# First layer norm split into four tile pairs across VectorE and ScalarE, with its transposes, counts and constant loads rearranged

A Trainium2 kernel in raw Bass, reviewed for correctness before it was run.

## The reference

~~~python
import numpy as np
import jax
import jax.numpy as jnp
def _softmax(x, axis=-1):
    return jax.nn.softmax(x, axis=axis)
def _gelu(x):
    return jax.nn.gelu(x, approximate=True)
def _silu(x):
    return jax.nn.silu(x)
def _sigmoid(x):
    return jax.nn.sigmoid(x)
def _layernorm(x, axis=-1, eps=1e-05):
    m = jnp.mean(x, axis=axis, keepdims=True)
    v = jnp.var(x, axis=axis, keepdims=True)
    return (x - m) / jnp.sqrt(v + eps)
def _scatter_add(tgt, idx, src, axis=0):
    return tgt.at[idx].add(src)
def _segment_sum(src, seg, n):
    return jax.ops.segment_sum(src, seg, n)
kernel_name = 'mk_macaron_d1_jaxref_r8_ae27de'
def setup_inputs(seed: int=0):
    np.random.seed(seed)
    _w = jnp.asarray
    def _L0_attn_setup():
        import math
        import jax, jax.numpy as jnp
        import numpy as np
        NUM_HEADS = 32
        HIDDEN = 512
        HEAD_DIM = HIDDEN // NUM_HEADS
        NEG_INF = -1e+30
        def _alibi_slopes(n: int) -> jnp.ndarray:
            cp2 = 2 ** math.floor(math.log2(n))
            base = 2.0 ** (-2.0 ** (-(math.log2(cp2) - 3)))
            slopes = base ** np.arange(1, cp2 + 1, dtype=np.float64)
            if cp2 != n:
                extra_base = 2.0 ** (-2.0 ** (-(math.log2(2 * cp2) - 3)))
                rem = min(cp2, n - cp2)
                extra = extra_base ** np.arange(1, 1 + 2 * rem, 2, dtype=np.float64)
                slopes = np.concatenate([slopes, extra])
            return jnp.asarray(slopes, dtype=jnp.float32)
        key = jax.random.key(seed)
        k1, k2, k3 = jax.random.split(key, 3)
        B, S = (2, 256)
        hidden_states = jax.random.normal(k1, (B, S, HIDDEN), dtype=jnp.float32)
        Wqkv = jax.random.normal(k2, (HIDDEN, NUM_HEADS * HEAD_DIM + 2 * HEAD_DIM), dtype=jnp.float32) * 0.02
        Wo = jax.random.normal(k3, (HIDDEN, HIDDEN), dtype=jnp.float32) * 0.02
        return {'hidden_states': hidden_states, 'Wqkv': Wqkv, 'Wo': Wo}
    _L0_attn_in = _L0_attn_setup()
    def _L0_ffn_setup():
        import jax, jax.numpy as jnp
        import numpy as np
        DIM = 512
        INTER = 128
        E = 16
        GROUPS = 4
        LIM = 2
        K = 2
        SHARED_INTER = 2 * INTER
        SCALE = 1.0
        key = jax.random.key(seed)
        ks = jax.random.split(key, 16)
        def n(k, shape, s=0.02):
            return jax.random.normal(k, shape, jnp.float32) * s
        return {'x': jax.random.normal(ks[0], (1, 256, DIM), jnp.float32), 'router_w': n(ks[1], (DIM, E)), 'router_b': n(ks[2], (E,)), 'router_bias': n(ks[3], (E,), 1.0), 'ew1': n(ks[4], (E, DIM, INTER)), 'eb1': n(ks[5], (E, INTER)), 'ew2': n(ks[6], (E, DIM, INTER)), 'eb2': n(ks[7], (E, INTER)), 'ew3': n(ks[8], (E, INTER, DIM)), 'eb3': n(ks[9], (E, DIM)), 'sw1': n(ks[10], (DIM, SHARED_INTER)), 'sb1': n(ks[11], (SHARED_INTER,)), 'sw2': n(ks[12], (DIM, SHARED_INTER)), 'sb2': n(ks[13], (SHARED_INTER,)), 'sw3': n(ks[14], (SHARED_INTER, DIM)), 'sb3': n(ks[15], (DIM,))}
    _L0_ffn_in = _L0_ffn_setup()
    _d = {'L0_attn_hidden_states': _L0_attn_in['hidden_states'], 'L0_attn_Wqkv': _L0_attn_in['Wqkv'], 'L0_attn_Wo': _L0_attn_in['Wo'], 'L0_ffn_router_w': _L0_ffn_in['router_w'], 'L0_ffn_router_b': _L0_ffn_in['router_b'], 'L0_ffn_router_bias': _L0_ffn_in['router_bias'], 'L0_ffn_ew1': _L0_ffn_in['ew1'], 'L0_ffn_eb1': _L0_ffn_in['eb1'], 'L0_ffn_ew2': _L0_ffn_in['ew2'], 'L0_ffn_eb2': _L0_ffn_in['eb2'], 'L0_ffn_ew3': _L0_ffn_in['ew3'], 'L0_ffn_eb3': _L0_ffn_in['eb3'], 'L0_ffn_sw1': _L0_ffn_in['sw1'], 'L0_ffn_sb1': _L0_ffn_in['sb1'], 'L0_ffn_sw2': _L0_ffn_in['sw2'], 'L0_ffn_sb2': _L0_ffn_in['sb2'], 'L0_ffn_sw3': _L0_ffn_in['sw3'], 'L0_ffn_sb3': _L0_ffn_in['sb3']}
    _x0 = _d['L0_attn_hidden_states']
    _d['L0_attn_hidden_states'] = jax.random.normal(jax.random.fold_in(jax.random.key(seed), 1), (4, 256, 512), dtype=_x0.dtype)
    del _x0
    return _d
def reference(L0_attn_hidden_states, L0_attn_Wqkv, L0_attn_Wo, L0_ffn_router_w, L0_ffn_router_b, L0_ffn_router_bias, L0_ffn_ew1, L0_ffn_eb1, L0_ffn_ew2, L0_ffn_eb2, L0_ffn_ew3, L0_ffn_eb3, L0_ffn_sw1, L0_ffn_sb1, L0_ffn_sw2, L0_ffn_sb2, L0_ffn_sw3, L0_ffn_sb3):
    def _L0_attn_ref(hidden_states, Wqkv, Wo):
        import math
        import jax, jax.numpy as jnp
        import numpy as np
        NUM_HEADS = 32
        HIDDEN = 512
        HEAD_DIM = HIDDEN // NUM_HEADS
        NEG_INF = -1e+30
        def _alibi_slopes(n: int) -> jnp.ndarray:
            cp2 = 2 ** math.floor(math.log2(n))
            base = 2.0 ** (-2.0 ** (-(math.log2(cp2) - 3)))
            slopes = base ** np.arange(1, cp2 + 1, dtype=np.float64)
            if cp2 != n:
                extra_base = 2.0 ** (-2.0 ** (-(math.log2(2 * cp2) - 3)))
                rem = min(cp2, n - cp2)
                extra = extra_base ** np.arange(1, 1 + 2 * rem, 2, dtype=np.float64)
                slopes = np.concatenate([slopes, extra])
            return jnp.asarray(slopes, dtype=jnp.float32)
        B, S, H = hidden_states.shape
        nH, d = (NUM_HEADS, HEAD_DIM)
        scale = d ** (-0.5)
        qkv = hidden_states @ Wqkv
        q = qkv[..., :nH * d].reshape(B, S, nH, d)
        k = qkv[..., nH * d:nH * d + d]
        v = qkv[..., nH * d + d:]
        scores = jnp.einsum('bqhd,bkd->bhqk', q, k) * scale
        pos_q = jnp.arange(S)[:, None]
        pos_k = jnp.arange(S)[None, :]
        slopes = _alibi_slopes(nH)
        alibi = slopes[:, None, None] * (pos_k - pos_q).astype(jnp.float32)
        causal = pos_k <= pos_q
        scores = jnp.where(causal[None, None], scores + alibi[None], NEG_INF)
        probs = jax.nn.softmax(scores, axis=-1)
        attn = jnp.einsum('bhqk,bkd->bqhd', probs, v).reshape(B, S, H)
        return attn @ Wo
    def _L0_ffn_ref(x, router_w, router_b, router_bias, ew1, eb1, ew2, eb2, ew3, eb3, sw1, sb1, sw2, sb2, sw3, sb3):
        import jax, jax.numpy as jnp
        import numpy as np
        DIM = 512
        INTER = 128
        E = 16
        GROUPS = 4
        LIM = 2
        K = 2
        SHARED_INTER = 2 * INTER
        SCALE = 1.0
        shape = x.shape
        xt = x.reshape(-1, DIM)
        T = xt.shape[0]
        logits = xt @ router_w + router_b
        scores = jax.nn.softmax(logits.astype(jnp.float32), axis=-1) + router_bias
        g = scores.reshape(T, GROUPS, E // GROUPS)
        _, gidx = jax.lax.top_k(g.max(axis=-1), LIM)
        keep = jnp.zeros((T, GROUPS), bool).at[jnp.arange(T)[:, None], gidx].set(True)
        masked = jnp.where(keep[:, :, None], g, -jnp.inf).reshape(T, E)
        _, idx = jax.lax.top_k(masked, K)
        vals = (jnp.take_along_axis(scores, idx, axis=1) * SCALE).astype(x.dtype)
        gate = jnp.zeros((T, E), x.dtype).at[jnp.arange(T)[:, None], idx].add(vals)
        def step(y, p):
            w1, b1, w2, b2, w3, b3, ge = p
            h = jax.nn.silu(xt @ w1 + b1) * (xt @ w2 + b2)
            return (y + ge[:, None] * (h @ w3 + b3), None)
        y, _ = jax.lax.scan(step, jnp.zeros_like(xt), (ew1, eb1, ew2, eb2, ew3, eb3, gate.T))
        z = jax.nn.silu(xt @ sw1 + sb1) * (xt @ sw2 + sb2) @ sw3 + sb3
        return (y + z).reshape(shape)
    x = L0_attn_hidden_states
    x = x + 0.5 * _L0_ffn_ref(_layernorm(x, axis=-1), L0_ffn_router_w, L0_ffn_router_b, L0_ffn_router_bias, L0_ffn_ew1, L0_ffn_eb1, L0_ffn_ew2, L0_ffn_eb2, L0_ffn_ew3, L0_ffn_eb3, L0_ffn_sw1, L0_ffn_sb1, L0_ffn_sw2, L0_ffn_sb2, L0_ffn_sw3, L0_ffn_sb3)
    x = x + _L0_attn_ref(_layernorm(x, axis=-1), L0_attn_Wqkv, L0_attn_Wo)
    x = x + 0.5 * _L0_ffn_ref(_layernorm(x, axis=-1), L0_ffn_router_w, L0_ffn_router_b, L0_ffn_router_bias, L0_ffn_ew1, L0_ffn_eb1, L0_ffn_ew2, L0_ffn_eb2, L0_ffn_ew3, L0_ffn_eb3, L0_ffn_sw1, L0_ffn_sb1, L0_ffn_sw2, L0_ffn_sb2, L0_ffn_sw3, L0_ffn_sb3)
    return x
_drawn_inputs = setup_inputs
def setup_inputs(seed=0):
    import zlib
    import numpy as np
    out = dict(_drawn_inputs(seed))
    spreads = {}
    factors = {'L0_ffn_router_w': 8.0,
     'L0_ffn_router_b': 193.066,
     'L0_ffn_eb1': 8.0,
     'L0_ffn_eb2': 8.0,
     'L0_ffn_sb1': 33.816,
     'L0_ffn_sb2': 32.871,
     'L0_ffn_sb3': 2.842}
    for name, (base, spread) in spreads.items():
        noise = np.random.default_rng([zlib.crc32(name.encode()), seed]).standard_normal(out[name].shape)
        drawn = base * np.exp(spread * noise) if base else spread * noise
        out[name] = jnp.asarray(drawn.astype(out[name].dtype))
    for name, factor in factors.items():
        out[name] = (out[name] * factor).astype(out[name].dtype)
    return out
~~~

## The kernel before

This version passed the check below.

Parts that the change does not touch are left out, as marked.

~~~python
from contextlib import ExitStack
import numpy as np
import concourse.bass as bass
from concourse import mybir
from concourse.alu_op_type import AluOpType as ALU
F32 = mybir.dt.float32
BF16 = mybir.dt.bfloat16
I32 = mybir.dt.int32
U32 = mybir.dt.uint32
ACT = mybir.ActivationFunctionType
AX_X = mybir.AxisListType.X
ds = bass.ds
P = 128
BATCH, SEQ, DIM = 4, 256, 512
TOKENS = BATCH * SEQ
NT = TOKENS // P
KC = DIM // P
E, GROUPS, INTER = 16, 4, 128
SHARED = 256
CHOICES = 2
JOBS = CHOICES * TOKENS // P + E - 1
JOBS_LEAST = CHOICES * TOKENS // P
ROWS_Y = CHOICES * TOKENS
EG = 4
FIRST = 6
AHEAD = 2
LEAD = 5
LAST = LEAD
BIASED = 3
DVE_TURNED = (5, 7)
LN_AT = (None, None, 4, 3)
EARLY = 2
JP = 32
HEADS, HD = 32, 16
QT = SEQ // P
NEG = -1e30
EPS = 1e-5
QPART = (0, 0, 0, 1, 1, 2)
KPART = (0, 1, 2, 0, 1, 0)
STEP = 16
STEPS = P // STEP - 1
SPREAD = len(QPART)
R_REST = SPREAD * HD
R_MAX = R_REST + 6 + QT * STEPS
ROWS = R_MAX + 3
GPART = (0, 0, 0, 1, 1, 2)
EPART = (0, 1, 2, 0, 1, 0)
GROWS = len(GPART) * (E + 1)
C_ID, C_IOTA, C_PIDX, C_ROW, C_PART, C_END = 0, 128, 256, 257, 273, 275
B_UP, B_ONE, B_ID, B_MASK, B_SEL, B_END = 0, 128, 256, 384, 512, 1024
# ... lines 51 to 59 left out
def shape_constants():
# ... lines 61 to 87 left out
    rows_k = np.concatenate([np.tile(pos, (3, 1)), np.ones((3, SEQ)), step_k, np.ones((3, SEQ))])
    rows_k = np.repeat(rows_k[:, None, :], BATCH, 1).astype(np.float32)
    return {"const_f": const_f, "const_b": const_b, "rows_q": np.ascontiguousarray(rows_q), "rows_k": rows_k}
def build(nc, x_in, wqkv_in, wo_in, rw_in, rb_in, rbias_in, ew1, eb1, ew2, eb2, ew3, eb3,
          sw1, sb1, sw2, sb2, sw3, sb3, const_f, const_b, rows_q, rows_k, out):
    with ExitStack() as ctx:
        def sb(name, shape, dt=F32):
            return ctx.enter_context(nc.sbuf_tensor(name, shape, dt))
        sems = {}
        def sem(name):
            if name not in sems:
                sems[name] = ctx.enter_context(nc.semaphore(name))
            return sems[name]
        xn_dram = nc.dram_tensor("xn_dram", (TOKENS, DIM), F32).ap()
        y_dram = nc.dram_tensor("y_dram", (ROWS_Y, DIM), F32).ap()
        q_dram = nc.dram_tensor("q_dram", (BATCH, 3, DIM, SEQ), BF16).ap()
        k_dram = nc.dram_tensor("k_dram", (BATCH, HD, len(KPART), SEQ), BF16).ap()
        m_dram = nc.dram_tensor("m_dram", (2, 3, 2, HEADS, P), BF16).ap()
# ... lines 106 to 137 left out
        WORDS = 16672
        arena = sb("arena", [P, WORDS])
        used = {"ffn": 0, "att": 0}
        def view(kind, shape, dt=F32, at=None):
            n = int(np.prod(shape[1:]))
            words = n if dt != BF16 else (n + 1) // 2
# ... lines 144 to 231 left out
        ps = ctx.enter_context(nc.psum_tensor("ps", [P, 8, 512], F32))
        PS_GU, PS_HT, PS_Y, PS_XT, PS_MISC = 0, 2, 3, 5, 7
        ps_logit = ps[:, PS_MISC, 0:256].rearrange("p (c j e) -> p j c e", c=2, j=NT // 2)[:, :, :, 0:E]
        ps_rank = ps[:, PS_MISC, 256:384].rearrange("p (t e) -> p t e", e=E)
        ps_count = ps[:, PS_MISC, 384:384 + E]
        ps_list = ps[:, PS_MISC, 416:416 + 2 * JP]
        PS_ST, PS_S, PS_O, PS_A = 0, 4, 6, 7
        def z_bank(t):
            return PS_HT if t == 7 else PS_Y + t % 2
        def bc(ap, shape):
            return ap.to_broadcast(shape)
        e3f = xgT[0:GROWS, 0].rearrange("p c q -> p (c q)")
        e3t = xgT[0:GROWS, 1].rearrange("p c q -> p (c q)")
        block = ctx.enter_context(nc.Block())
        LN = ((range(0, NT // 2), range(NT // 2, NT)), tuple(range(QT * b, QT * (b + 1)) for b in range(BATCH)))
        ITEMS = (0, 1, None, 2, 3)
        K_RUNS = ((0, 3), (3, 2), (5, 1))
        FIRST_COUNTS = ((1, 2),) * 8 + ((2, 2),) * 2
        def first_heads(b, n):
            i = len(ITEMS) * (b - 2) + n
            at = sum(c for counts in FIRST_COUNTS[:i] for c in counts)
            half = at + FIRST_COUNTS[i][0]
            return range(at, half), range(half, half + FIRST_COUNTS[i][1])
        def xa_bank(b, t):
            return PS_S + t if b < 2 else PS_S
        def turned(b, half):
            return ps[0:HEADS, PS_S, 0:P] if (b, half) == (0, 0) else ps[0:HEADS, PS_O, SEQ:SEQ + P]
        def inverse_bank(b, half):
            return PS_S if (b + 2, half) == (BATCH, 1) else PS_A
        def at_bank(b, t):
            return PS_S + 1 - t if b + 2 == BATCH else PS_O if b + 1 == BATCH and t == 1 else PS_A
        Q_INS = (16 * (len(QPART) + 1), 16 * len(QPART))
        def experts_in(eng, e, part):
            w = (ew1, ew2)[part]
            eng.dma_start(w12[:, e:e + EG, :, part * INTER:(part + 1) * INTER].rearrange("p e c f -> p (e c) f"),
                          w[e:e + EG].rearrange("e (c p) f -> p (e c) f", p=P)).then_inc(sem(f"ew_in{e // EG}"), 16)
        def k_rows(eng, b):
            eng.dma_start(kT[0:R_REST, b], k_dram[b].rearrange("d r t -> (d r) t")).then_inc(sem(f"q_in{b % 2}0"), 16)
        def ffn_sp(f):
            for t in range(NT):
                nc.sync.wait_ge(sem("xn"), NT * f + t + 1)
                nc.sync.dma_start(xn_dram[t * P:(t + 1) * P, :], xn[:, t, :]).then_inc(sem("xn_out"), 16)
            if f == 1:
                nc.sync.wait_ge(sem("a_wo"), NT)
                nc.sync.dma_start(sw3s, sw3.rearrange("(c p) d -> p c d", p=P)).then_inc(sem("wo_in"), 16)
            if f == 0:
                for e in range(0, E, EG):
                    for part in range(2):
                        if e > 0:
                            experts_in(nc.sync, e, part)
                    nc.sync.dma_start(w3[:, e:e + EG, :], ew3[e:e + EG].rearrange("e p d -> p e d")).then_inc(sem(f"ew_in{e // EG}"), 16)
            if f == 0:
                nc.sync.dma_start(wkv, wqkv_in[:, DIM:].rearrange("(c p) n -> p c n", p=P)).then_inc(sem("wqkv_in"), 16)
            nc.sync.wait_ge(sem("jex"), f + 1)
            rest = nc.sync.value_load(jm[:], min_val=JOBS_LEAST // 2 - AHEAD, max_val=JOBS // 2 - AHEAD)
            outs = nc.sync.to_reg(16 * rest + 32)
            nc.sync.wait_ge(sem(f"y_out{f}_1"), outs)
            nc.sync.wait_ge(sem(f"y_out{f}_0"), outs)
            nc.sync.wait_ge(sem("y_end"), 16 * (f + 1))
            def y_rows(tiles):
                for t in tiles:
                    nc.sync.dma_start(yg[:, t], y_dram.rearrange("(c n) d -> n c d", c=CHOICES)[t * P:(t + 1) * P]).then_inc(sem(f"yg{t}"), 16)
            y_rows(range(4))
            if f == 0:
                nc.sync.dma_start(wq, wqkv_in[:, 0:DIM].rearrange("(c p) n -> p c n", p=P)).then_inc(sem("wqkv_in"), 16)
            nc.sync.wait_ge(sem("s_gu"), NT * f + NT - 2)
            y_rows(range(4, NT - 1))
            nc.sync.wait_ge(sem("s_gu"), NT * f + NT)
            y_rows((NT - 1,))
            if f == 0:
                nc.sync.wait_ge(sem("s_z"), NT)
                for g in range(2):
                    nc.sync.dma_start(wo[g::2], wo_in.rearrange("(c g p) n -> g p c n", g=2, p=P // 2)[g]).then_inc(sem("wo_in"), 16)
        def att_sp():
            sp = nc.sync
            def outs(b, items=range(len(ITEMS))):
                for n in items:
                    c = ITEMS[n]
                    sp.wait_ge(sem("parts"), len(ITEMS) * b + n + 1)
                    if c is None:
                        for at, count in K_RUNS:
                            sp.dma_start(k_dram[b, :, at:at + count], kp[:, 0:count]).then_inc(sem("k_out"), 16)
                    else:
                        sp.dma_start(q_dram[b, :, c * P:(c + 1) * P, :].rearrange("k p t -> p k t"), qp[:, :, c, :]).then_inc(sem(f"q_out{c}"), 16)
            def q_rows(b, first, last, of=range(len(QPART))):
                p = b % 2
                for c in range(first // 8, last // 8):
# ... lines 319 to 325 left out
                if first == 0:
                    sp.wait_ge(sem("k_out"), 16 * len(K_RUNS) * (b + 1))
                    k_rows(sp, b)
            def m_store(b, half):
# ... lines 330 to 395 left out
        def _(sp):
            for n in range(0, NT, 2):
                sp.dma_start(x[:, n:n + 2, :], x_in[n * P:(n + 2) * P, :].rearrange("(t p) d -> p t d", p=P)).then_inc(sem(f"x_in{n // 2}"), 16)
            sp.wait_ge(sem("pool_set"), 1)
            sp.dma_start(rw[:, :, 0:E], rw_in.rearrange("(c p) e -> p c e", p=P)).then_inc(sem("small_in"), 16)
            sp.dma_start(rbc[:, 0, :], rb_in.partition_broadcast(P)).then_inc(sem("small_in"), 16)
            sp.dma_start(rbc[:, 1, :], rbias_in.partition_broadcast(P)).then_inc(sem("small_in"), 16)
            sp.dma_start(shb[:, 0, :], sb1.rearrange("(c p) -> p c", p=P), allow_slow_non_contiguous=True).then_inc(sem("shb_in"), 16)
            sp.dma_start(shb[:, 1, :], sb2.rearrange("(c p) -> p c", p=P), allow_slow_non_contiguous=True).then_inc(sem("shb_in"), 16)
            for n in range(len(EPART)):
                sp.dma_start(e3f[n * E:(n + 1) * E, :], eb3).then_inc(sem("e3_in"), 16)
            sp.dma_start(e3f[len(EPART) * E:, :], sb3.partition_broadcast(len(EPART))).then_inc(sem("e3_in"), 16)
            sp.dma_start(eb[:, 0:INTER], eb1).then_inc(sem("bias_in"), 16)
            sp.dma_start(eb[:, INTER:], eb2).then_inc(sem("bias_in"), 16)
# ... lines 410 to 417 left out
        def bias_parts():
            pool = nc.gpsimd
            pool.wait_ge(sem("e3_in"), 16 * (len(EPART) + 1))
            pool.wait_ge(sem("cf_in"), 16)
            done = [0]
# ... lines 423 to 436 left out
                ins.then_inc(sem("gparts"), 1)
                pool.wait_ge(sem("gparts"), done[0])
            def part(n, count=1):
                return gparts[:, :, n * E:(n + count) * E].rearrange("p t (n e) -> p t n e", e=E)
            pool.wait_ge(sem("gate"), f + 1)
            for n in range(len(GPART)):
                pool.memset(gparts[:, :, len(GPART) * E + n], 1.0 if GPART[n] == 0 else 0.0)
            link(pool.tensor_copy(part(0, 3), bc(gate[:, :, None, :], [P, NT, 3, E])))
            link(pool.tensor_tensor(grest[:], gate[:], part(0)[:, :, 0, :], ALU.subtract))
            link(pool.tensor_copy(part(3, 2), bc(grest[:, :, None, :], [P, NT, 2, E])))
            link(pool.tensor_tensor(part(5)[:, :, 0, :], grest[:], part(3)[:, :, 0, :], ALU.subtract))
        def ln_rstd(f, n):
            nc.gpsimd.wait_ge(sem("var"), 2 * f + n + 1)
            at = slice(LN[f][n][0], LN[f][n][-1] + 1)
            nc.gpsimd.tensor_tensor(rstd[:, at], varE[:, at], neghalf[:, at], ALU.pow).then_inc(sem("rstd"), 1)
        def ffn_pool(f):
            pool = nc.gpsimd
            if f == 0:
                ln_rstd(0, 0)
                ln_rstd(0, 1)
                bias_parts()
            gate_parts(f)
            pool.wait_ge(sem("jex"), f + 1)
            rest = pool.value_load(jm[:], min_val=JOBS_LEAST // 2 - AHEAD, max_val=JOBS // 2 - AHEAD)
            pool.wait_ge(sem("xn_out"), 16 * NT * f + 16 * NT)
            pool.wait_ge(sem("list"), f + 1)
            def gather(j):
                if j >= 4:
                    pool.wait_ge(sem(f"xgt{f}"), j - 3 if j < 6 else j - 1)
                place, n = (xg_first[:, j - 2, :], j) if j in (2, 3) else (xg[:, j % 2, :], j % 2)
                pool.indirect_dma_start(place, None, xn_dram,
                                        bass.IndirectOffsetOnAxis(ap=listu[:, j:j + 1], axis=0)).then_inc(sem(f"xg{f}_{n}"), 16)
# ... lines 469 to 493 left out
        def att_rstd(b):
            nc.gpsimd.wait_ge(sem("a_var"), b + 1)
            nc.gpsimd.tensor_tensor(rstd[:, 2 * b:2 * b + 2], varE[:, 2 * b:2 * b + 2], neghalf[:, 0:2], ALU.pow).then_inc(sem("a_rstd"), 1)
        def att_pool():
            pool = nc.gpsimd
# ... lines 499 to 560 left out
                        maxima_parts(b + 1, 0)
                    if q == 2 and b >= 1 and more:
                        inverse_rest(b - 1)
                    if q == 3 and b >= 1 and more:
                        inverse_low()
                    if q == LN_AT[b]:
                        ln_rstd(1, b - 2)
            ln_rstd(1, 2)
            ln_rstd(1, 3)
        @block.gpsimd
        def _(pool):
            pool.memset(rw[:], 0.0).then_inc(sem("pool_set"), 1)
            pool.dma_start(cb[:], const_b).then_inc(sem("cb_in"), 16)
            pool.memset(neghalf[:], -0.5).then_inc(sem("pool_set"), 1)
            for g in range(1, E // EG):
                pool.memset(mark[:, g:g + 1], 0.0).then_inc(sem(f"ew_in{g}"), 1)
            pool.wait_ge(sem("pool_set"), 2)
            ffn_pool(0)
            att_pool()
            ffn_pool(1)
        def xn_bank(f, t):
            return (PS_XT if f == 0 else PS_S) + t % 2
        def xnT_copy(f, t):
            nc.scalar.wait_ge(sem("xt"), NT * f + t + 1)
            if f == 0 and t > DVE_TURNED[0]:
                nc.scalar.wait_ge(sem("xnT"), t)
            nc.scalar.copy(xnT[:, t].rearrange("p c q -> p (c q)"), ps[:, xn_bank(f, t), :]).then_inc(sem("xnT"), 1)
        def ffn_act(f):
            act = nc.scalar
            def shared_silu(t):
                act.wait_ge(sem("s_gu"), NT * f + t + 1)
                if f == 0 and t == 0:
                    act.wait_ge(sem("shb_in"), 32)
                act.activation(sg[:, t % 2, :], ps[:, PS_GU + t % 2, 0:SHARED], ACT.Silu, bias=shb[:, 0, t % 2:t % 2 + 1]).then_inc(sem("s_silu"), 1)
            if f == 1:
                shared_silu(0)
            for t in range(NT) if f == 0 else LN[1][-1]:
                if f == 1 or t not in DVE_TURNED:
                    xnT_copy(f, t)
            if f == 1:
                shared_silu(1)
            act.wait_ge(sem("lt"), f + 1)
            act.copy(lgT[:], ps[:, PS_XT, 0:2 * P]).then_inc(sem("lgT"), 1)
            act.wait_ge(sem("lg"), f + 1)
            act.activation(t16[:].rearrange("p t e -> p (t e)"), lg[:].rearrange("p t e -> p (t e)"), ACT.Exp).then_inc(sem("rexp"), 1)
            def shared(first, last):
                for t in range(first, last):
                    if t == 4 + f:
                        for n in range(2):
                            act.wait_ge(sem("gt"), 2 * f + n + 1)
                            act.copy(gateT[:, 4 * n:4 * n + 4, :].rearrange("e t q -> e (t q)"), ps[0:GROWS, PS_XT + n, :]).then_inc(sem("gateT"), 1)
                    if not (f == 1 and t < EARLY):
                        shared_silu(t)
# ... lines 614 to 627 left out
            def gather_copy(j, par):
                act.wait_ge(sem(f"xgt{f}"), j + 1)
                act.copy(xgT[:, par].rearrange("p c q -> p (c q)"), ps[:, PS_XT + par, :]).then_inc(sem(f"xgT{f}"), 1)
            def silu(j, par):
                act.wait_ge(sem(f"gu{f}"), j + 1)
                act.activation(sg[:, par, 0:INTER], ps[:, PS_GU + par, 0:P], ACT.Silu, bias=ebj[:, 0, ds(j, 1)]).then_inc(sem(f"silu{f}"), 1)
            def weights_copy(j, par, e):
                if not (type(j) is int and j < 2):
# ... lines 636 to 665 left out
        def att_act():
            act = nc.scalar
            def xa_copy(b, tiles):
                if b >= 2:
                    act.wait_ge(sem("a_q"), KC * (b - 1))
# ... lines 671 to 675 left out
            def item(b, n):
                c = ITEMS[n]
                if c is None:
                    act.wait_ge(sem("a_k"), b + 1)
                    if b >= 1:
                        act.wait_ge(sem("k_out"), 16 * len(K_RUNS) * b)
                        act.wait_ge(sem("a_v"), b)
                    act.mul(kp[:, 0, :], ps[0:HD, PS_A, 0:SEQ], HD ** -0.5)
# ... lines 684 to 712 left out
            def exps(n):
                if n == 0:
                    act.wait_ge(sem("a_q"), KC * BATCH)
                    act.wait_ge(sem("a_k"), BATCH)
                    act.wait_ge(sem("parts"), len(ITEMS) * BATCH)
                if n == 1:
                    for c in range(KC):
# ... lines 720 to 747 left out
                    if q == 2 and b >= 1 and b + 1 < BATCH:
                        inverse_high(b - 1)
            outputs(8 * BATCH - 1)
            for t in range(4):
                xnT_copy(1, t)
            xnT_copy(1, 4)
            xnT_copy(1, 5)
        @block.scalar
        def _(act):
            act.dma_start(cf[:], const_f).then_inc(sem("cf_in"), 16)
            act.wait_ge(sem("pool_set"), 2)
            act.copy(mark[:, 0:1], neghalf[:, 0:1])
            act.wait_ge(sem("x_in2"), 16)
            act.dma_start(sw12[:, :, 0:SHARED], sw1.rearrange("(c p) f -> p c f", p=P)).then_inc(sem("sw_in"), 16)
            act.dma_start(sw12[:, :, SHARED:], sw2.rearrange("(c p) f -> p c f", p=P)).then_inc(sem("sw_in"), 16)
            act.dma_start(sw3s[:], sw3.rearrange("(c p) d -> p c d", p=P)).then_inc(sem("sw_in"), 16)
            experts_in(act, 0, 0)
            ffn_act(0)
            att_act()
            ffn_act(1)
        def ln_sums(tiles):
            dve = nc.vector
            dve.wait_ge(sem(f"x_in{tiles[0] // 2}"), 16)
            for t in tiles:
                ins = dve.bn_stats(st[:, t, :], x[:, t, :])
            if tiles[-1] in (LN[0][0][-1], LN[0][1][-1]):
                ins.then_inc(sem("ln"), 1)
        def ln_stats(f, n):
            dve = nc.vector
            tiles = LN[f][n]
            if f == 0:
                dve.wait_ge(sem("ln"), 2 * n + 1)
            else:
                dve.wait_ge(sem("stats"), tiles[-1] + 1)
            for t in tiles:
                ins = dve.bn_aggr(mv[:, t, :], st[:, t, :])
            ins.then_inc(sem("ln"), 1)
            dve.wait_ge(sem("ln"), 2 * n + 2 if f == 0 else 5 + n)
            at = slice(tiles[0], tiles[-1] + 1)
            dve.tensor_scalar(varE[:, at], mv[:, at, 1], EPS, None, ALU.add).then_inc(sem("var"), 1)
        def ln_rows(f, t):
            dve = nc.vector
            dve.wait_ge(sem("rstd"), 2 * f + 1 + [t in tiles for tiles in LN[f]].index(True))
            dve.tensor_scalar(xn[:, t, :], x[:, t, :], mv[:, t, 0:1], rstd[:, t:t + 1],
                              ALU.subtract, ALU.mult).then_inc(sem("xn"), 1)
        def ffn_dve(f):
            dve = nc.vector
            count = [0]
            chain = sem(f"chain{f}")
            def link(ins):
                count[0] += 1
                ins.then_inc(chain, 1)
                dve.wait_ge(chain, count[0])
            def shared_h(t):
                dve.wait_ge(sem("s_silu"), NT * f + t + 1)
                if f == 0 and t == 0:
                    dve.wait_ge(sem("shb_in"), 32)
                if t >= 4:
                    dve.wait_ge(sem("s_z"), NT * f + 2 * (t // 2) - 2)
                dve.scalar_tensor_tensor(out=hidden[t // 2 % 2][:, t % 2, :], in0=ps[:, PS_GU + t % 2, SHARED:],
                                         scalar=shb[:, 1, t % 2:t % 2 + 1], in1=sg[:, t % 2, :],
                                         op0=ALU.add, op1=ALU.mult).then_inc(sem("s_h"), 1)
            if f == 0:
                ln_sums((0, 1))
                ln_sums((2, 3))
                ln_stats(0, 0)
                ln_sums((4, 5))
                ln_rows(0, 0)
                ln_rows(0, 1)
                ln_sums((6, 7))
                ln_stats(0, 1)
                for t in range(2, NT):
                    ln_rows(0, t)
                for t in DVE_TURNED:
                    dve.wait_ge(sem("xt"), t + 1)
                    dve.wait_ge(sem("xnT"), t)
                    dve.tensor_copy(xnT[:, t].rearrange("p c q -> p (c q)"), ps[:, xn_bank(0, t), :]).then_inc(sem("xnT"), 1)
            else:
                ln_stats(1, BATCH - 1)
                for t in LN[1][-1]:
                    ln_rows(1, t)
                shared_h(0)
                shared_h(1)
            def logits():
                if f == 0:
                    dve.wait_ge(sem("cf_in"), 16)
                    dve.wait_ge(sem("small_in"), 48)
                dve.wait_ge(sem("logit"), f + 1)
                link(dve.tensor_tensor(lg[:].rearrange("p (j c) e -> p j c e", c=2), ps_logit,
                                       bc(rbc[:, 0:1, None, :], [P, NT // 2, 2, E]), ALU.add))
                link(dve.tensor_reduce(red[:], lg[:], AX_X, ALU.max))
                dve.tensor_tensor(lg[:], lg[:], bc(red[:, :, None], [P, NT, E]), ALU.subtract).then_inc(sem("lg"), 1)
# ... lines 840 to 881 left out
            def weights_needed():
                link(dve.tensor_tensor(later[:], iota[0:1, EG:E:EG], bc(jexf[0:1, 4:5], [1, E // EG - 1]), ALU.is_le))
                dve.tensor_scalar(need[:], later[:], 48.0, 1.0, ALU.mult, ALU.add).then_inc(sem("need"), 1)
            def slots(between):
                dve.wait_ge(sem("rank"), f + 1)
# ... lines 887 to 922 left out
                dve.tensor_tensor(onehot_j[:, :, 1, :], onehot_j[:, :, 1, :], bc(cf[:, C_ROW:C_ROW + n, None], [P, n, JP]),
                                  ALU.mult).then_inc(sem("onehot"), 1)
            def token_list():
                dve.wait_ge(sem("listed"), f + 1)
# ... lines 927 to 931 left out
            def shared_x(t):
                dve.wait_ge(sem("s_z"), NT * f + t + 1)
                dve.scalar_tensor_tensor(out=x[:, t, :], in0=ps[:, z_bank(t), :], scalar=0.5, in1=x[:, t, :],
                                         op0=ALU.mult, op1=ALU.add).then_inc(sem("s_x"), 1)
            def pairs_x(t):
                dve.wait_ge(sem(f"yg{t}"), 16 * (f + 1))
# ... lines 938 to 943 left out
                dve.scalar_tensor_tensor(out=x[:, t, :], in0=yg[:, t, 1, :], scalar=hv[:, t, 1:2], in1=x[:, t, :],
                                         op0=ALU.mult, op1=ALU.add).then_inc(sem("comb"), 1)
            def biases_x(t):
                dve.wait_ge(sem("c"), BIASED * f + t + 1)
                dve.wait_ge(sem("s_x"), NT * f + t + 1)
                dve.scalar_tensor_tensor(out=x[:, t, :], in0=ps[:, PS_XT + t % 2, :], scalar=0.5, in1=x[:, t, :],
                                         op0=ALU.mult, op1=ALU.add).then_inc(sem("biased"), 1)
            logits()
            scores()
# ... lines 953 to 977 left out
            def gated(j, par):
                dve.wait_ge(sem(f"silu{f}"), j + 1)
                dve.scalar_tensor_tensor(out=hj[:, par, :], in0=ps[:, PS_GU + par, P:2 * P], scalar=ebj[:, 1, ds(j, 1)], in1=sg[:, par, 0:P],
                                         op0=ALU.add, op1=ALU.mult).then_inc(sem(f"h{f}"), 1)
            def rows_out(j, par, first=False):
                dve.wait_ge(sem(f"y{f}"), j + 1)
                if not first:
                    dve.wait_ge(sem(f"y_out{f}_{par}"), first_stores(j, par))
                dve.tensor_copy(ysb[:, par, :], ps[:, PS_Y + par, :]).then_inc(sem(f"y_sb{f}"), 1)
            def last_rows_out(j, par):
                dve.wait_ge(sem(f"y{f}"), j + 1)
                dve.tensor_copy(ysb[:, 2, :], ps[:, PS_Y + par, :]).then_inc(sem(f"y_sb{f}"), 1)
            def first_stores(j, par):
                return 8 * (j - par)
# ... lines 992 to 1046 left out
        def att_dve(pairs_x, shared_h, shared_x):
# ... lines 1048 to 1078 left out
            def invert_half(b, half):
# ... lines 1080 to 1083 left out
                at = sums[b % 2][:, half * P:(half + 1) * P]
                dve.reciprocal(at, at).then_inc(sem("a_inv"), 1)
            def split(b):
                link(dve.tensor_copy(inverse[:, 0], sums[b % 2]))
# ... lines 1088 to 1090 left out
            def normalise(b, half):
                dve.wait_ge(sem("inverted"), 2 * b + half + 1)
                two = aT[b % 2][:, 2 * half:2 * half + 2].rearrange("p c t -> p (c t)")
                dve.tensor_tensor(two, ps[:, inverse_bank(b, half), :], two, ALU.mult).then_inc(sem("normed"), 1)
            def normalise_last(c):
                p, b = KC * (BATCH - 1) + c, BATCH - 1
# ... lines 1097 to 1100 left out
                dve.wait_ge(sem("a_rec"), c + 1)
                dve.tensor_tensor(aT[b % 2][:, c, :], aT[b % 2][:, c, :], s, ALU.mult).then_inc(sem("normed_last"), 1)
            def residual(b, t):
                dve.wait_ge(sem("a_wo"), QT * b + t + 1)
                at = QT * b + t
                dve.tensor_tensor(x[:, at, :], ps[:, at_bank(b, t), :], x[:, at, :], ALU.add).then_inc(sem("att_x"), 1)
            def row_stats(t):
                dve.wait_ge(sem("att_x"), t + 1)
                dve.bn_stats(st[:, t, :], x[:, t, :]).then_inc(sem("stats"), 1)
            pairs_x(0)
            shared_h(7)
# ... lines 1112 to 1210 left out
            ln_rows(1, 4)
            ln_rows(1, 5)
            for t in range(QT):
                residual(BATCH - 1, t)
            for t in range(QT):
                row_stats(QT * (BATCH - 1) + t)
        @block.vector
        def _(dve):
            att_dve(*ffn_dve(0))
            ffn_dve(1)
        def xn_turn(f, t):
            pe = nc.tensor
            pe.wait_ge(sem("xn"), NT * f + t + 1)
            if t >= 2:
                pe.wait_ge(sem("xnT"), NT * f + t - 1)
            for c in range(KC):
                ins = pe.transpose(ps[:, xn_bank(f, t), c * P:(c + 1) * P], xn[:, t, c * P:(c + 1) * P], ident)
            ins.then_inc(sem("xt"), 1)
        def shared_up(f, t, parts=(0, 1)):
            pe = nc.tensor
            pair, half = t // 2, t % 2
            if t >= 2:
                pe.wait_ge(sem("s_h"), NT * f + t - 1)
            for part in parts:
                cols = slice(part * SHARED + half * P, part * SHARED + half * P + P)
                o = ps[:, PS_GU + half, part * SHARED:(part + 1) * SHARED].rearrange("p (t q) -> p t q", t=2)
                for c in range(KC):
                    ins = pe.matmul(o, sw12[:, c, cols], xnT[:, 2 * pair:2 * pair + 2, c, :], start=(c == 0), stop=(c == KC - 1))
            if 1 in parts:
                ins.then_inc(sem("s_gu"), 1)
        def ffn_pe(f):
            pe = nc.tensor
            if f == 0:
                for t in range(NT):
                    xn_turn(f, t)
            else:
                for t in LN[1][-1]:
                    xn_turn(f, t)
                shared_up(1, 1, (1,))
            pe.wait_ge(sem("xnT"), NT * f + NT)
            if f == 0:
                pe.wait_ge(sem("small_in"), 48)
            for c in range(KC):
                for j in range(NT // 2):
                    for t in range(2):
                        ins = pe.matmul(ps[32 * j:32 * j + 32, PS_XT, t * P:(t + 1) * P], rw[:, c, :], xnT[:, 2 * j + t, c, :],
                                        start=(c == 0 and t == 0), stop=(c == KC - 1), skip_group_check=True)
            ins.then_inc(sem("lt"), 1)
            def logits():
                pe.wait_ge(sem("lgT"), f + 1)
                for t in range(2):
                    ins = pe.transpose(ps[:, PS_MISC, t * P:(t + 1) * P], lgT[:, t * P:(t + 1) * P], ident)
                ins.then_inc(sem("logit"), 1)
            logits()
            if f == 0:
                pe.wait_ge(sem("sw_in"), 48)
                pe.wait_ge(sem("cb_in"), 16)
            def shared_down(t):
                pe.wait_ge(sem("s_h"), NT * f + 2 * (t // 2) + 2)
                if t >= 2:
                    pe.wait_ge(sem("s_x"), NT * f + t - 1)
                own = t >= BIASED
                for c in range(SHARED // P):
                    ins = pe.matmul(ps[:, z_bank(t), :], hidden[t // 2 % 2][:, c, t % 2 * P:(t % 2 + 1) * P], sw3s[:, c, :],
                                    start=(c == 0), stop=(c == SHARED // P - 1 and not own))
                if own:
                    pe.wait_ge(sem("gateT"), 2 * f + 2)
                    ins = pe.matmul(ps[:, z_bank(t), :], gateT[:, t, :], e3x[:], start=False, stop=True)
                ins.then_inc(sem("s_z"), 1)
# ... lines 1280 to 1296 left out
            def gates():
                pe.wait_ge(sem("gparts"), 4 * (f + 1))
                pe.wait_ge(sem("lgT"), f + 1)
                for t in range(NT):
                    ins = pe.matmul(ps[0:GROWS, PS_XT + t // 4, (t % 4) * P:(t % 4 + 1) * P], gparts[:, t, :], identb, start=True, stop=True)
                    if t % 4 == 3:
                        ins.then_inc(sem("gt"), 1)
            def biases(tiles):
                for t in tiles:
                    pe.wait_ge(sem("gateT"), 2 * f + 2)
                    if t >= 2:
                        pe.wait_ge(sem("biased"), BIASED * f + t - 1)
                    pe.matmul(ps[:, PS_XT + t % 2, :], gateT[:, t, :], e3x[:], start=True, stop=True).then_inc(sem("c"), 1)
            def job_biases():
                if f == 0:
                    pe.wait_ge(sem("bias_in"), 32)
                pe.wait_ge(sem("of_job"), f + 1)
                for n in range(2):
                    ins = pe.matmul(ps[:, PS_HT, n * JP:(n + 1) * JP], eb[:, n * INTER:(n + 1) * INTER], of_job[:], start=True, stop=True)
                ins.then_inc(sem("job_bias"), 1)
            for t in range(FIRST):
                if not (f == 1 and t < EARLY):
                    shared_up(f, t)
                if t == 2 and f == 1:
                    pe.wait_ge(sem("wo_in"), 48)
                if t == 4 and f == 1:
                    gates()
                if t >= 2:
                    shared_down(t - 2)
                if t == 2 + f:
                    ranks()
                if t == 3 and f == 0:
                    gates()
                if t == 4 + f:
                    listing()
            biases((0, 1))
            shared_down(4)
            pe.wait_ge(sem("jex"), f + 1)
            rest = pe.value_load(jm[:], min_val=JOBS_LEAST // 2 - AHEAD, max_val=JOBS // 2 - AHEAD)
            biases((2,))
# ... lines 1337 to 1356 left out
            def down(j, par, e, before=None):
                pe.wait_ge(sem(f"h{f}"), j + 1)
                if before is not None:
                    pe.wait_ge(sem(f"y_sb{f}"), before)
                pe.matmul(ps[:, PS_Y + par, :], hj[:, par, :], w3[:, ds(e, 1), :], start=True, stop=True).then_inc(sem(f"y{f}"), 1)
            pe.wait_ge(sem("biased"), BIASED * (f + 1))
            turn(0, 0, 16)
# ... lines 1364 to 1396 left out
        def att_pe(shared_down):
# ... lines 1398 to 1406 left out
            def q_product(b, c, chunks=range(KC)):
                if 0 in chunks:
# ... lines 1409 to 1411 left out
                    if b >= 1:
                        pe.wait_ge(sem("rest"), len(ITEMS) * (b - 1) + ITEMS.index(c) + 1)
                for k in chunks:
                    ins = pe.matmul(ps[:, PS_ST + c, 0:SEQ], wq[:, k, c * P:(c + 1) * P], xaT[b % 2][:, k, :], start=(k == 0), stop=(k == KC - 1))
# ... lines 1416 to 1429 left out
            def scores(b, h, bank):
# ... lines 1431 to 1440 left out
                pe.matmul(o[:, P:3 * P], qside[0:R_MAX, p, h, P:2 * P], kT[0:R_MAX, b, :], start=False, stop=True,
                          skip_group_check=True).then_inc(sem("s_done"), 1)
            def scores_t(b, g):
                n = 16 * b + g
# ... lines 1445 to 1452 left out
                pe.matmul(ps[:, bank + 1, 0:2 * P], kT[0:ROWS, b, P:2 * P], qside[0:ROWS, p, 2 * g:2 * g + 2, P:2 * P],
                          start=True, stop=True).then_inc(sem("st_done"), 1)
            behind = [0]
            def weigh(n, turn=None):
# ... lines 1457 to 1606 left out
_INS = ['L0_attn_hidden_states', 'L0_attn_Wqkv', 'L0_attn_Wo', 'L0_ffn_router_w', 'L0_ffn_router_b', 'L0_ffn_router_bias',
        'L0_ffn_ew1', 'L0_ffn_eb1', 'L0_ffn_ew2', 'L0_ffn_eb2', 'L0_ffn_ew3', 'L0_ffn_eb3',
        'L0_ffn_sw1', 'L0_ffn_sb1', 'L0_ffn_sw2', 'L0_ffn_sb2', 'L0_ffn_sw3', 'L0_ffn_sb3']
def kernel(**inputs):
# ... lines 1611 to 1618 left out
    for name, a in named.items():
# ... lines 1620 to 1622 left out
        args.append(nc.dram_tensor(f"in_{name}_dram", a.shape, _mybir.dt.from_np(a.dtype), kind="ExternalInput").ap())
    args.append(nc.dram_tensor("out_0_dram", (TOKENS, DIM), _mybir.dt.float32, kind="ExternalOutput").ap())
# ... lines 1625 to 1628 left out
~~~

## The change

The change shortens the start of the kernel. The first layer norm runs in four pairs of tiles instead of two halves, and ScalarE normalises rows 2 and 3 as `Identity(rstd * x - mean * rstd)` while VectorE does the other six. The transposes of the normalised rows rotate over four PSUM banks instead of two, and VectorE keeps only the copy of tile 7. The loads of `cb` and `sw3s` are waited for later, just before their first use on TensorE.

~~~diff
--- before.py
+++ after.py
@@ -26,9 +26,10 @@
 AHEAD = 2
 LEAD = 5
 LAST = LEAD
 BIASED = 3
-DVE_TURNED = (5, 7)
+DVE_TURNED = 7
+ACT_ROWS = (2, 3)
 LN_AT = (None, None, 4, 3)
 EARLY = 2
 JP = 32
 HEADS, HD = 32, 16
@@ -242,9 +243,9 @@
             return ap.to_broadcast(shape)
         e3f = xgT[0:GROWS, 0].rearrange("p c q -> p (c q)")
         e3t = xgT[0:GROWS, 1].rearrange("p c q -> p (c q)")
         block = ctx.enter_context(nc.Block())
-        LN = ((range(0, NT // 2), range(NT // 2, NT)), tuple(range(QT * b, QT * (b + 1)) for b in range(BATCH)))
+        LN = tuple(range(QT * b, QT * (b + 1)) for b in range(BATCH))
         ITEMS = (0, 1, None, 2, 3)
         K_RUNS = ((0, 3), (3, 2), (5, 1))
         FIRST_COUNTS = ((1, 2),) * 8 + ((2, 2),) * 2
         def first_heads(b, n):
@@ -266,11 +267,17 @@
             eng.dma_start(w12[:, e:e + EG, :, part * INTER:(part + 1) * INTER].rearrange("p e c f -> p (e c) f"),
                           w[e:e + EG].rearrange("e (c p) f -> p (e c) f", p=P)).then_inc(sem(f"ew_in{e // EG}"), 16)
         def k_rows(eng, b):
             eng.dma_start(kT[0:R_REST, b], k_dram[b].rearrange("d r t -> (d r) t")).then_inc(sem(f"q_in{b % 2}0"), 16)
+        def xn_wait(eng, f, t):
+            of_act = sum(n <= t for n in ACT_ROWS)
+            if f == 0 and t in ACT_ROWS:
+                eng.wait_ge(sem("xn_act"), of_act)
+            else:
+                eng.wait_ge(sem("xn"), t + 1 - of_act if f == 0 else NT - len(ACT_ROWS) + t + 1)
         def ffn_sp(f):
             for t in range(NT):
-                nc.sync.wait_ge(sem("xn"), NT * f + t + 1)
+                xn_wait(nc.sync, f, t)
                 nc.sync.dma_start(xn_dram[t * P:(t + 1) * P, :], xn[:, t, :]).then_inc(sem("xn_out"), 16)
             if f == 1:
                 nc.sync.wait_ge(sem("a_wo"), NT)
                 nc.sync.dma_start(sw3s, sw3.rearrange("(c p) d -> p c d", p=P)).then_inc(sem("wo_in"), 16)
@@ -445,16 +452,17 @@
             link(pool.tensor_tensor(grest[:], gate[:], part(0)[:, :, 0, :], ALU.subtract))
             link(pool.tensor_copy(part(3, 2), bc(grest[:, :, None, :], [P, NT, 2, E])))
             link(pool.tensor_tensor(part(5)[:, :, 0, :], grest[:], part(3)[:, :, 0, :], ALU.subtract))
         def ln_rstd(f, n):
-            nc.gpsimd.wait_ge(sem("var"), 2 * f + n + 1)
-            at = slice(LN[f][n][0], LN[f][n][-1] + 1)
+            nc.gpsimd.wait_ge(sem("var"), BATCH * f + n + 1)
+            at = slice(LN[n][0], LN[n][-1] + 1)
             nc.gpsimd.tensor_tensor(rstd[:, at], varE[:, at], neghalf[:, at], ALU.pow).then_inc(sem("rstd"), 1)
         def ffn_pool(f):
             pool = nc.gpsimd
             if f == 0:
-                ln_rstd(0, 0)
-                ln_rstd(0, 1)
+                for n in range(BATCH):
+                    ln_rstd(0, n)
+                pool.dma_start(cb[:], const_b).then_inc(sem("cb_in"), 16)
                 bias_parts()
             gate_parts(f)
             pool.wait_ge(sem("jex"), f + 1)
             rest = pool.value_load(jm[:], min_val=JOBS_LEAST // 2 - AHEAD, max_val=JOBS // 2 - AHEAD)
@@ -569,22 +577,19 @@
             ln_rstd(1, 3)
         @block.gpsimd
         def _(pool):
             pool.memset(rw[:], 0.0).then_inc(sem("pool_set"), 1)
-            pool.dma_start(cb[:], const_b).then_inc(sem("cb_in"), 16)
             pool.memset(neghalf[:], -0.5).then_inc(sem("pool_set"), 1)
             for g in range(1, E // EG):
                 pool.memset(mark[:, g:g + 1], 0.0).then_inc(sem(f"ew_in{g}"), 1)
             pool.wait_ge(sem("pool_set"), 2)
             ffn_pool(0)
             att_pool()
             ffn_pool(1)
         def xn_bank(f, t):
-            return (PS_XT if f == 0 else PS_S) + t % 2
+            return (PS_XT, PS_XT + 1, PS_Y, PS_Y + 1)[t % 4] if f == 0 else PS_S + t % 2
         def xnT_copy(f, t):
             nc.scalar.wait_ge(sem("xt"), NT * f + t + 1)
-            if f == 0 and t > DVE_TURNED[0]:
-                nc.scalar.wait_ge(sem("xnT"), t)
             nc.scalar.copy(xnT[:, t].rearrange("p c q -> p (c q)"), ps[:, xn_bank(f, t), :]).then_inc(sem("xnT"), 1)
         def ffn_act(f):
             act = nc.scalar
             def shared_silu(t):
@@ -593,10 +598,14 @@
                     act.wait_ge(sem("shb_in"), 32)
                 act.activation(sg[:, t % 2, :], ps[:, PS_GU + t % 2, 0:SHARED], ACT.Silu, bias=shb[:, 0, t % 2:t % 2 + 1]).then_inc(sem("s_silu"), 1)
             if f == 1:
                 shared_silu(0)
-            for t in range(NT) if f == 0 else LN[1][-1]:
-                if f == 1 or t not in DVE_TURNED:
+            if f == 0:
+                for t in ACT_ROWS:
+                    act.wait_ge(sem("shift"), 1)
+                    act.activation(xn[:, t, :], x[:, t, :], ACT.Identity, bias=varE[:, t:t + 1], scale=rstd[:, t:t + 1]).then_inc(sem("xn_act"), 1)
+            for t in range(NT) if f == 0 else LN[-1]:
+                if f == 1 or t != DVE_TURNED:
                     xnT_copy(f, t)
             if f == 1:
                 shared_silu(1)
             act.wait_ge(sem("lt"), f + 1)
@@ -756,39 +765,43 @@
         def _(act):
             act.dma_start(cf[:], const_f).then_inc(sem("cf_in"), 16)
             act.wait_ge(sem("pool_set"), 2)
             act.copy(mark[:, 0:1], neghalf[:, 0:1])
-            act.wait_ge(sem("x_in2"), 16)
+            act.wait_ge(sem("x_in1"), 16)
             act.dma_start(sw12[:, :, 0:SHARED], sw1.rearrange("(c p) f -> p c f", p=P)).then_inc(sem("sw_in"), 16)
             act.dma_start(sw12[:, :, SHARED:], sw2.rearrange("(c p) f -> p c f", p=P)).then_inc(sem("sw_in"), 16)
-            act.dma_start(sw3s[:], sw3.rearrange("(c p) d -> p c d", p=P)).then_inc(sem("sw_in"), 16)
+            act.dma_start(sw3s[:], sw3.rearrange("(c p) d -> p c d", p=P)).then_inc(sem("sw3_in"), 16)
             experts_in(act, 0, 0)
             ffn_act(0)
             att_act()
             ffn_act(1)
-        def ln_sums(tiles):
+        def ln_sums(n):
             dve = nc.vector
-            dve.wait_ge(sem(f"x_in{tiles[0] // 2}"), 16)
-            for t in tiles:
+            dve.wait_ge(sem(f"x_in{n}"), 16)
+            for t in LN[n]:
                 ins = dve.bn_stats(st[:, t, :], x[:, t, :])
-            if tiles[-1] in (LN[0][0][-1], LN[0][1][-1]):
-                ins.then_inc(sem("ln"), 1)
+            ins.then_inc(sem("ln"), 1)
         def ln_stats(f, n):
             dve = nc.vector
-            tiles = LN[f][n]
             if f == 0:
-                dve.wait_ge(sem("ln"), 2 * n + 1)
+                dve.wait_ge(sem("ln"), n + 1)
             else:
-                dve.wait_ge(sem("stats"), tiles[-1] + 1)
-            for t in tiles:
+                dve.wait_ge(sem("stats"), LN[n][-1] + 1)
+            for t in LN[n]:
                 ins = dve.bn_aggr(mv[:, t, :], st[:, t, :])
-            ins.then_inc(sem("ln"), 1)
-            dve.wait_ge(sem("ln"), 2 * n + 2 if f == 0 else 5 + n)
-            at = slice(tiles[0], tiles[-1] + 1)
+            ins.then_inc(sem("aggr"), 1)
+            dve.wait_ge(sem("aggr"), BATCH * f + n + 1)
+            at = slice(LN[n][0], LN[n][-1] + 1)
             dve.tensor_scalar(varE[:, at], mv[:, at, 1], EPS, None, ALU.add).then_inc(sem("var"), 1)
+        def ln_shift(n):
+            dve = nc.vector
+            at = slice(LN[n][0], LN[n][-1] + 1)
+            dve.wait_ge(sem("rstd"), n + 1)
+            dve.scalar_tensor_tensor(out=varE[:, at], in0=mv[:, at, 0], scalar=-1.0, in1=rstd[:, at],
+                                     op0=ALU.mult, op1=ALU.mult).then_inc(sem("shift"), 1)
         def ln_rows(f, t):
             dve = nc.vector
-            dve.wait_ge(sem("rstd"), 2 * f + 1 + [t in tiles for tiles in LN[f]].index(True))
+            dve.wait_ge(sem("rstd"), BATCH * f + t // QT + 1)
             dve.tensor_scalar(xn[:, t, :], x[:, t, :], mv[:, t, 0:1], rstd[:, t:t + 1],
                               ALU.subtract, ALU.mult).then_inc(sem("xn"), 1)
         def ffn_dve(f):
             dve = nc.vector
@@ -807,25 +820,28 @@
                 dve.scalar_tensor_tensor(out=hidden[t // 2 % 2][:, t % 2, :], in0=ps[:, PS_GU + t % 2, SHARED:],
                                          scalar=shb[:, 1, t % 2:t % 2 + 1], in1=sg[:, t % 2, :],
                                          op0=ALU.add, op1=ALU.mult).then_inc(sem("s_h"), 1)
             if f == 0:
-                ln_sums((0, 1))
-                ln_sums((2, 3))
+                ln_sums(0)
                 ln_stats(0, 0)
-                ln_sums((4, 5))
+                ln_sums(1)
+                ln_stats(0, 1)
                 ln_rows(0, 0)
                 ln_rows(0, 1)
-                ln_sums((6, 7))
-                ln_stats(0, 1)
-                for t in range(2, NT):
-                    ln_rows(0, t)
-                for t in DVE_TURNED:
-                    dve.wait_ge(sem("xt"), t + 1)
-                    dve.wait_ge(sem("xnT"), t)
-                    dve.tensor_copy(xnT[:, t].rearrange("p c q -> p (c q)"), ps[:, xn_bank(0, t), :]).then_inc(sem("xnT"), 1)
+                ln_shift(1)
+                ln_sums(2)
+                ln_stats(0, 2)
+                ln_sums(3)
+                ln_stats(0, 3)
+                ln_rows(0, 4)
+                ln_rows(0, 5)
+                ln_rows(0, 6)
+                ln_rows(0, 7)
+                dve.wait_ge(sem("xt"), DVE_TURNED + 1)
+                dve.tensor_copy(xnT[:, DVE_TURNED].rearrange("p c q -> p (c q)"), ps[:, xn_bank(0, DVE_TURNED), :]).then_inc(sem("xnT_dve"), 1)
             else:
                 ln_stats(1, BATCH - 1)
-                for t in LN[1][-1]:
+                for t in LN[-1]:
                     ln_rows(1, t)
                 shared_h(0)
                 shared_h(1)
             def logits():
@@ -1219,11 +1235,13 @@
             att_dve(*ffn_dve(0))
             ffn_dve(1)
         def xn_turn(f, t):
             pe = nc.tensor
-            pe.wait_ge(sem("xn"), NT * f + t + 1)
-            if t >= 2:
-                pe.wait_ge(sem("xnT"), NT * f + t - 1)
+            xn_wait(pe, f, t)
+            if f == 0 and t >= 4:
+                pe.wait_ge(sem("xnT"), t - 3)
+            elif f == 1 and t >= 2:
+                pe.wait_ge(sem("xnT"), NT - 1 + t - 1)
             for c in range(KC):
                 ins = pe.transpose(ps[:, xn_bank(f, t), c * P:(c + 1) * P], xn[:, t, c * P:(c + 1) * P], ident)
             ins.then_inc(sem("xt"), 1)
         def shared_up(f, t, parts=(0, 1)):
@@ -1243,12 +1261,13 @@
             if f == 0:
                 for t in range(NT):
                     xn_turn(f, t)
             else:
-                for t in LN[1][-1]:
+                for t in LN[-1]:
                     xn_turn(f, t)
                 shared_up(1, 1, (1,))
-            pe.wait_ge(sem("xnT"), NT * f + NT)
+            pe.wait_ge(sem("xnT_dve"), 1)
+            pe.wait_ge(sem("xnT"), NT * f + NT - 1)
             if f == 0:
                 pe.wait_ge(sem("small_in"), 48)
             for c in range(KC):
                 for j in range(NT // 2):
@@ -1262,10 +1281,9 @@
                     ins = pe.transpose(ps[:, PS_MISC, t * P:(t + 1) * P], lgT[:, t * P:(t + 1) * P], ident)
                 ins.then_inc(sem("logit"), 1)
             logits()
             if f == 0:
-                pe.wait_ge(sem("sw_in"), 48)
-                pe.wait_ge(sem("cb_in"), 16)
+                pe.wait_ge(sem("sw_in"), 32)
             def shared_down(t):
                 pe.wait_ge(sem("s_h"), NT * f + 2 * (t // 2) + 2)
                 if t >= 2:
                     pe.wait_ge(sem("s_x"), NT * f + t - 1)
@@ -1320,8 +1338,11 @@
                 if t == 2 and f == 1:
                     pe.wait_ge(sem("wo_in"), 48)
                 if t == 4 and f == 1:
                     gates()
+                if (t, f) == (2, 0):
+                    pe.wait_ge(sem("sw3_in"), 16)
+                    pe.wait_ge(sem("cb_in"), 16)
                 if t >= 2:
                     shared_down(t - 2)
                 if t == 2 + f:
                     ranks()
~~~

## The check

The check is the build for the chip, then a run in the instruction-level simulator with its race detector on. The run must end, and the outputs must be finite and agree with the reference within bounds. The ways it can end:

A. it passes
B. a data race: two accesses to the same memory (SBUF, PSUM or DRAM) that nothing orders, a PSUM bank conflict among them
C. a semaphore race: a wait that different increments can meet, or an increment or clear that is not ordered with a wait and can change what the wait sees
D. deadlock or hang: instructions wait on each other for ever, whether the build finds the cycle, the simulator stops, or the run times out
E. NaN or inf turns up in an output or on the way
F. wrong values: finite, but they differ from the reference by more than the check allows
G. a read of memory that was never written or still holds another tile's data, or an access out of bounds
H. the build refuses the kernel: no space, an operand or instruction that the hardware rules do not allow, or a check of the builder such as low-precision accumulation
I. the chip stops the program with an error

## The review, before the run

The riskiest part is the recounting of shared semaphores, because both FFN passes use the same ones.

**`xn` and `xn_act`.** In pass 0 VectorE calls `ln_rows` for tiles 0, 1, 4, 5, 6 and 7, which gives six increments. `xn_wait` asks for 1, 2, then `xn_act` 1 and 2, then `xn` 3, 4, 5, 6. In pass 1 it asks for `NT - len(ACT_ROWS) + t + 1`, which is 7 to 14, and 6 + 8 = 14 arrive. Each semaphore has one incrementing engine.

**`xnT` and `xnT_dve`.** ScalarE copies tiles 0 to 6 in pass 0 (7 increments) and all eight in pass 1, making 15. TensorE waits for `NT * f + NT - 1`, so 7 and 15, plus `xnT_dve` 1. Pass 1 bank reuse waits for `NT - 1 + t - 1`, which means tile t-2 has been copied. Splitting off `xnT_dve` also leaves `xnT` with a single writer.

**PSUM banks.** `xn_bank` in pass 0 gives banks 5, 6, 3, 4. Tile t reuses the bank of t-4, and `xnT >= t - 3` means copy t-4 is done. Tile 7 lands in bank 4 after the copy of tile 3, VectorE reads it after `xt` 8, and TensorE waits for `xnT_dve` before anything else. The router product in bank 5 and `shared_down` in banks 3 and 4 both follow that wait, so no bank conflict was found.

**`ln`, `aggr`, `var`, `rstd`.** `ln` reaches 4 in pass 0 and is waited for at n+1. `aggr` and `var` reach 4, then continue at 4+n+1 in pass 1. `rstd` gets four increments in order from GpSimd, and `ln_rows` asks for `BATCH * f + t // QT + 1`. The old offset was 2 for two halves and the new one is 4 for four pairs, so they agree.

**Reuse of `varE[:, 2:4]`.** `ln_shift(1)` overwrites it after `rstd >= 2`, so GpSimd's `pow` has finished reading. `mv` is ready because VectorE waited for `aggr`. ScalarE reads it after `shift` 1, which also carries `rstd` transitively. Later writes of `varE` and `rstd` come after VectorE has waited for `xt` 8, which follows `xn_act` 2. `x[:, 2:4]` is covered by the direct `x_in1` wait, and its later update in `shared_x` follows `s_z`.

**Operands.** The Trainium skill's page "ScalarE: Activation LUTs" gives `func(scale * in + bias)` with per-partition pointer operands for both. `varE[:, t:t+1]` and `rstd[:, t:t+1]` are such columns. `ln_shift` yields (-1 · mean) · rstd, so the result equals `(x - mean) * rstd` up to fp32 rounding. A routing flip from that rounding is very unlikely.

**Loads.** `sw_in` now totals 32 and is waited for at 32 before `shared_up`, which reads only `sw12`. `sw3_in` and `cb_in` are waited for at `(t, f) == (2, 0)`, before `shared_down(0)`, `ranks()` and, at t = 3, `gates()` with `identb`. `logits()` uses `ident`, which is a different name from the `identb` that `gates()` uses. In pass 1 `sw3s` is still guarded by `wo_in` 48.

**Deadlock.** GpSimd issues the `cb` load after four `ln_rstd` calls, which need only VectorE and the `x` loads. ScalarE waits for `shift`, which needs GpSimd and VectorE only. VectorE waits for `xt` 8, which needs ScalarE copies 0 to 3, and ScalarE has by then done its rows. No cycle was found.

**Flattened `LN`.** The visible uses became `LN[-1]` and `LN[n]`. `DVE_TURNED` as an integer is compared with `!=` and indexed consistently. `neghalf[:, 6:8]` lies within the range already used.

**Least trusted.** The late `cb_in` wait deserves the least trust, because a reader of `cb` in an omitted line on another engine could have relied on the earlier TensorE wait. The visible readers are on TensorE after the new wait. An omitted wait with an old `xnT` or `xn` count is the other possibility, but the old offsets show that attention adds nothing to those counters beyond the second pass's own counts.

Chances: A 90%, B 3%, C 1%, D 2%, E 0.5%, F 1.5%, G 0.5%, H 1%, I 0.5%.

Forecast: A

## The result

The version passed the check. It also gave the right result on a Trainium2 chip.

## Why

The run ended clean. The code printed above explains this as follows; every broken variant named here is not run.

**Two engines write the normalised rows.** VectorE increments `xn` and ScalarE increments `xn_act`, so each count has one source. VectorE makes tiles 0, 1, 4, 5, 6 and 7, and `t + 1 - of_act` asks for 1, 2, 3, 4, 5 and 6. Tiles 2 and 3 ask for `xn_act` 1 and 2. In the second pass the request is `NT - len(ACT_ROWS) + t + 1`, which is 7 to 14, against 6 + 8 increments. With one shared counter, VectorE's row 4 could have been the third increment while row 2 was still unwritten. TensorE would then have transposed an unfinished row.

**The recount of `xnT`.** ScalarE copies seven tiles in the first pass and VectorE's copy of tile 7 counts on `xnT_dve`. The waits are `NT * f + NT - 1`, so 7 and 15, plus `xnT_dve` 1. Had the wait stayed at `NT * f + NT`, TensorE would have stood at 8 with 7 arrived. ScalarE's next step is the wait on `lt`, which TensorE increments only after that point, so both would have stopped.

**Four transpose banks.** `xn_bank` gives banks 5, 6, 3 and 4 by `t % 4`. Tile t reuses the bank of tile t-4, and `pe.wait_ge(sem("xnT"), t - 3)` means copies 0 to t-4 are done. Only ScalarE's copies can meet these waits, since `xnT_dve` is separate. Banks 3, 4 and 5 get their next users, the router product and `shared_down`, after TensorE has waited for all eight copies.

**`varE` reused as the bias.** `ln_shift(1)` overwrites columns 2 and 3, which GpSimd reads as the base of `pow`. `dve.wait_ge(sem("rstd"), n + 1)` asks for 2, so that `pow` has ended. `mv` is settled by the `aggr` wait in `ln_stats`. ScalarE then waits for `shift`, which implies that `rstd` is ready. Without the `rstd` wait the write would have been unordered with GpSimd's read, and could have used an unwritten `rstd`.

**No cycle.** On VectorE, `ln_shift(1)` stands before the wait for `xt` at `DVE_TURNED + 1`. On ScalarE, the rows stand before `xnT_copy(0, 0)`. On TensorE, tile 2 waits for `xn_act` and tile 4 for the first copy. GpSimd's `ln_rstd(0, 1)` waits for `var` 2, which VectorE gives before `ln_shift(1)`. If `ln_shift(1)` stood after the `xt` wait, VectorE would wait for TensorE, TensorE at tile 2 for ScalarE, and ScalarE for VectorE.

**Loads.** `sw_in` now receives 32 and is awaited at 32; keeping 48 would have hung. `sw3_in` and `cb_in` are awaited at `(t, f) == (2, 0)`, ahead of `shared_down(0)` and `ranks()`, and so ahead of `gates()`.

**Numerics.** The bias is `-mean * rstd`, so ScalarE's rows equal the old formula up to fp32 rounding. The check accepted that.

The evidence does not settle how close any routing choice came to flipping, whether other inputs would agree, or how much time the change saves.

## On a chip

A simulator pass leaves open whether the engines' real timing and ScalarE's rounding in `Identity` give the same routing choices on silicon. The run on a Trainium2 chip gave a right result, which speaks for the inputs and the timing of that run. The code supplies the ordering on semaphores; nothing shown says how closely the simulator models that rounding.

## The review in hindsight

The forecast of A was right. The deciding step was counting each changed semaphore over both passes: `xn` 6 then 14, `xnT` 7 then 15, `sw_in` 32. It also followed the chain from `rstd` through `shift` to ScalarE.

One sentence is looser than the code: "Later writes of `varE` and `rstd` come after VectorE has waited for `xt` 8". `ln_stats(0, 2)` and `ln_stats(0, 3)` write `varE`, and GpSimd writes the matching `rstd`, before that wait. This is harmless, because those are columns 4 to 7 while ScalarE reads columns 2 and 3. The disjoint slices close that part, and the `xt` wait closes only the later reuse of the same columns.

The place it trusted least, the late `cb_in` wait, turned out to hold.

## What to carry to other kernels

When work moves from one engine to another, give each engine its own counter where their finishing order is free and a wait asks for less than their total, and recount every wait in all passes that share it. When a scratch column is given a second meaning, name every reader of the old value and the wait that shows each has ended. When a load is split off a shared semaphore, lower the old total and place the new wait, direct or carried transitively, before the first use on every engine that reads the data.
